# Graph network layers: typed edge sums, edge-feature products and normalisation

A Trainium2 kernel in Tile, and a series of changes to it. Each change is traced through the code, then its result is given.

The main path runs as one hand-synchronised critical section on fixed tiles: a 41200-word arena carved by word offset for each phase, and an eight-bank PSUM tile. In the first layer GpSimd gathers rows of `ytab` for 256 groups of eight edge tiles, VectorE builds one-hot matrices and splits rows into three bf16 parts, and TensorE sums them into banks 0 and 1, which VectorE reduces into `win`. From group 8 on, `matrices` also builds 256 units of weight and count matrices through banks 2 to 6 and stores them in DRAM for later layers. `Flow` objects count each engine's marked instructions and `Landing` objects count DMA increments, and `after` waits on those marks. If `bad` is not zero, a Tile-scheduled general version computes the output instead.

## The inputs

The reference program's inputs, by name, type and shape:

~~~text
x: float32 [8192, 32]
src: int32 [262144]
dst: int32 [262144]
edge_attr_32: float32 [262144, 32]
edge_attr_4: float32 [262144, 4]
edge_type_64: int32 [262144]
edge_weight: float32 [262144]
L0_gnn_weight: float32 [64, 32, 32]
L3_gnn_W1: float32 [32, 64]
L3_gnn_b1: float32 [64]
L3_gnn_W2: float32 [64, 256]
L3_gnn_b2: float32 [256]
L3_gnn_si_w0: float32 [8, 8]
L3_gnn_si_w1: float32 [8, 8]
~~~

## The kernel

This version passes the check below. Parts that the changes do not touch are left out, as marked.

~~~python
from contextlib import ExitStack
import numpy as np
import concourse.bacc as bacc
import concourse.bass as bass
import concourse.tile as tile
from concourse import mybir
from concourse._compat import with_exitstack
from concourse.bass_utils import run_bass_kernel_spmd
from concourse.masks import make_identity
FP = mybir.dt.float32
BF = mybir.dt.bfloat16
I32 = mybir.dt.int32
AF = mybir.ActivationFunctionType
OP = mybir.AluOpType
AX = mybir.AxisListType
PSUM = bass.MemoryType.PSUM
DRAM = bass.MemoryType.DRAM
P = 128
N = 8192
E = 262144
D = 32
R = 64
NB = N // P
EPS = 1e-5
ALPHA = 0.25
C110 = 1.0 / np.sqrt(3.0)
SI = 1.0 / np.sqrt(8.0)
TT = E // P
GT = 8
GG = TT // GT
WS = N // GG
WT = 32
LC = 8
NC = E // P
TG = 4
GE = TG * P
NPAD = NB * GE
NSLOT = E + NPAD
NG = NSLOT // GE
SG = 8
NSG = NG // SG
ST = SG * TG
NT = NSLOT // P
W = 40
BC = 16
CH = 64
CC = 512
NCC = P * D // CC
class Flow:
    def __init__(self, tc, engine, name):
        self.e, self.n, self.seen = engine, 0, {}
        self.sem = tc.alloc_semaphore(f"{name}_done")
    def after(self, *marks):
        for sem, n in filter(None, marks):
            if self.seen.get(id(sem), 0) < n:
                self.e.wait_ge(sem, n)
                self.seen[id(sem)] = n
        return self.e
    def mark(self, ins):
        ins.then_inc(self.sem, 1)
        self.n += 1
        self.seen_self = self.n
        return (self.sem, self.n)
class Landing:
    def __init__(self, tc, name):
        self.sem, self.n = tc.alloc_semaphore(name), 0
    def add(self, ins):
        ins.then_inc(self.sem, 16)
        self.n += 16
        return (self.sem, self.n)
    def mark(self):
        return (self.sem, self.n)
MS = 64
RG = 4
NU = N // 8
CB = 256
WB = 4
AW = 41200
U8 = mybir.dt.uint8
@with_exitstack
def in_order(ctx: ExitStack, tc, x, a, w0, w1, b1, w2, si, keep):
    nc = tc.nc
    dram = ctx.enter_context(tc.tile_pool(name="fdram", bufs=1, space=DRAM))
    const = ctx.enter_context(tc.tile_pool(name="fconst", bufs=1))
    pool = ctx.enter_context(tc.tile_pool(name="fps", bufs=1, space=PSUM))
    m = {}
    m["ytab"] = dram.tile([N * R, D], FP, name="fytab")
    m["xtab"] = dram.tile([N, D], FP, name="fxtab")
    m["hist"] = dram.tile([GG + 4, 8, 16], FP, name="fhist")
    m["amat"] = dram.tile([P, NU * 512], FP, name="famat")
    m["cmat"] = dram.tile([P, NU * 512], U8, name="fcmat")
    def sb(name, shape, dt=FP):
        m[name] = const.tile(shape, dt, name="f_" + name)
    sb("x_b", [P, NB, D])
    for name, dt in (("src", I32), ("row", I32), ("rel", FP)):
        sb(name, [P, TT], dt)
    sb("ident", [P, P])
    sb("shift", [P, 10 * WS])
    sb("iota_s", [P, P])
    sb("iota_b", [P, 16], BF)
    sb("pair", [P, P, 2], BF)
    sb("stack", [P, D])
    sb("upper", [P, P])
    sb("small", [P, 8])
# ... lines 105 to 107 left out
    m["bank"] = pool.tile([P, 8, 512], FP, name="bank")
    res = keep.tile([P, NB, D], FP, name="x_a")
    m["x_a"] = res
    bad = keep.tile([1, 1], I32, name="bad")
    with tc.tile_critical():
        raw_layers(tc, x, a, w0, w1, b1, w2, si, m, bad)
    return res, bad
def raw_layers(tc, x, a, w0, w1, b1, w2, si, m, bad):
    nc = tc.nc
    PE, V, A, G, S = (Flow(tc, e, n) for e, n in ((nc.tensor, "pe"), (nc.vector, "dve"), (nc.scalar, "act"),
                                                  (nc.gpsimd, "pool"), (nc.sync, "sp")))
    bank, arena = m["bank"], m["arena"]
    x_a, x_b, src, row, rel = (m[k] for k in ("x_a", "x_b", "src", "row", "rel"))
    ident, shift, stack, small = (m[k] for k in ("ident", "shift", "stack", "small"))
    iota_s = m["iota_s"]
    ytab, xtab, hist, amat, cmat = (m[k] for k in ("ytab", "xtab", "hist", "amat", "cmat"))
    class Carve:
        def __init__(self, at=0):
            self.at = at
        def __call__(self, *shape, dt=FP, parts=P):
            n = int(np.prod(shape))
            words = n // {BF: 2, U8: 4}.get(dt, 1)
            v = arena[:parts, self.at:self.at + words]
            if dt != FP:
                v = v.bitcast(dt)
            self.at += words
            assert self.at <= AW, self.at
            if len(shape) == 2:
                v = v.rearrange("p (a b) -> p a b", b=shape[1])
            elif len(shape) == 3:
                v = v.rearrange("p (a b c) -> p a b c", b=shape[1], c=shape[2])
            elif len(shape) == 4:
                v = v.rearrange("p (a b c d) -> p a b c d", b=shape[1], c=shape[2], d=shape[3])
            return v
    def load(q, sem, dest, source):
        return Landing(tc, sem).add(q.e.dma_start(dest, source))
    def now(f):
        return (f.sem, f.n)
    def own(f, ins):
        mk = f.mark(ins)
        f.after(mk)
        return mk
    cut = Carve()
    meta_l = cut(P, 32, dt=BF)
    meta_k = cut(P, 32, dt=BF)
    meta_w = cut(P, 32)
    oh_l = cut(2, 8, P, 2, dt=BF)
    oh_k = cut(2, 8, 4 * 64, 2, dt=BF).rearrange("p b k (w s) r -> p b k w s r", s=64)
    st_a = cut(2, 4, 2, 256)
    st_c = cut(2, 4, 2, 256, dt=U8)
    cut(2048)
    w_p = cut(3, WB * 16, dt=BF)
    w_r = cut(2, WB * 16)
    xg = cut(4, WT, D)
    oh = cut(4, GT // 2, P, 2, dt=BF)
    xp = cut(4, GT, 3, D, dt=BF)
    xr = cut(2, GT * D)
    win = cut(GG, D)
    rel_b = cut(TT, dt=BF)
    end0 = cut.at
    cut = Carve(8192)
    rg = cut(64, MS, 3)
    rgi = rg.rearrange("p a b c -> p (a b c)").bitcast(I32).rearrange("p (a b c) -> p a b c", b=MS, c=3)
    cut = Carve(8192)
    nxt = cut(TT, dt=I32)
    base = cut(GG, GT, dt=I32)
    cut = Carve()
    oh_lo = cut(16 * GT, 16, 16, dt=BF)
    oh_hi = [cut(8 * GT, 16, 8, dt=BF)]
    dg = cut
    dg4, pre, idx, idx2 = dg(4, 64), dg(2, 64), dg(64, dt=I32), dg(64, dt=I32)
    NY = 5
    ys = cut(NY, 4, 512)
    w0_s = cut(R * D)
    xT = cut(NB // 4, P)
    oh_hi.append(cut(8 * GT, 16, 8, dt=BF))
    mask = cut(16, 16)
    c16 = cut(16, 16)
# ... lines 186 to 188 left out
    digits = x_b.rearrange("p d f -> p (d f)")
    hi_b = digits[:, 0:TT // 2].bitcast(BF)
    lo_b = digits[:, TT // 2:TT].bitcast(BF)
    iota = bank[:, 7, 0:P]
    iota2 = bank[:, 7, 0:P].bitcast(BF).rearrange("p (c r) -> p c r", r=2)
    w_ps = bank[:, 7, P:P + 3 * WB * 8]
    wv_ = w_ps.bitcast(BF).rearrange("p (c n) -> p c n", c=3)
    x_ps = bank[:, 7, 2 * P:2 * P + GT * D]
    dsti = rel.bitcast(I32)
    x_in = load(A, "ld_xt", xT.rearrange("p j n -> p (j n)"), a["xT"])
    w_ld = Landing(tc, "ld_w0")
# ... lines 200 to 207 left out
    zm = V.mark(V.e.memset(z, 0.0))
    g2 = G.mark(G.e.iota(base, pattern=[[WS, GG], [0, GT]], base=-WS, channel_multiplier=0))
    g0 = G.mark(G.e.iota(iota_s, pattern=[[1, P]], base=0, channel_multiplier=0,
                         allow_small_or_imprecise_dtypes=True))
    own(G, G.e.memset(ident, 0.0))
    g1 = G.mark(G.e.affine_select(out=ident, in_=ident, compare_op=OP.not_equal, fill=1.0, base=0,
# ... lines 214 to 221 left out
    g4 = G.mark(G.e.affine_select(out=mask, in_=mask, compare_op=OP.is_ge, fill=0.0, base=7,
                                  pattern=[[0, 16], [8, 16]], channel_multiplier=-1))
    nm = G.mark(G.e.iota(node, pattern=[[1, 64]], base=0, channel_multiplier=64,
                         allow_small_or_imprecise_dtypes=True))
    eps, ok = small[:, 0:1], small[:, 2:6]
    V.e.memset(eps, EPS)
    V.e.memset(small[:, 1:2], 1.0)
    V.after(g0)
    V.e.tensor_copy(m["iota_b"], iota_s[:, 0:16])
    pair = m["pair"]
    own(V, V.e.tensor_copy(pair, iota_s[:, :, None].to_broadcast([P, P, 2])))
    V.e.tensor_copy(iota, pair.rearrange("p c r -> p (c r)").bitcast(FP))
    V.after(g1, z0)
    V.e.tensor_copy(ids, ident)
    for q in range(4):
# ... lines 237 to 239 left out
    def beginnings():
        bf, xi = base.rearrange("p g t -> p (g t)"), x_a.rearrange("p d f -> p (d f)").bitcast(I32)
        V.after(dst_in, g2)
        own(V, V.e.tensor_tensor(bf, dsti, bf, op=OP.subtract))
        own(V, V.e.tensor_scalar(xi, bf, 15, None, op0=OP.bitwise_and))
        own(V, V.e.tensor_copy(lo_b.rearrange("p (n t g) -> p n t g", t=GT, g=16),
                               xi.rearrange("p (n g t) -> p n t g", t=GT, g=16)))
        own(V, V.e.tensor_scalar(xi, bf, 4, None, op0=OP.arith_shift_right))
        V.e.tensor_copy(hi_b.rearrange("p (n t g) -> p n t g", t=GT, g=16),
                        xi.rearrange("p (n g t) -> p n t g", t=GT, g=16))
        V.after(nxt_in)
        own(V, V.e.tensor_tensor(nxt, dsti, nxt, op=OP.is_gt))
        V.e.tensor_reduce(ok[:, 2:3], nxt, AX.X, OP.max)
        own(V, V.e.tensor_copy(rel, bf))
        for c in range(16):
            V.e.tensor_scalar(oh_lo[:, :, c, :], lo_b.rearrange("p (k g) -> p k g", g=16), float(c), None, op0=OP.is_equal)
        for h in range(2):
            n = 1024
            begun[h] = V.mark(V.e.tensor_tensor(oh_hi[h].rearrange("p k g c -> p (k g) c"),
                                                m["iota_b"][:, None, 0:8].to_broadcast([P, n, 8]),
                                                hi_b[:, n * h:n * (h + 1), None].to_broadcast([P, n, 8]), op=OP.is_equal))
        S.after(zm)
        h_ld = Landing(tc, "st_hist")
# ... lines 263 to 269 left out
        for k in range(8):
            PE.after(begun[k // 4], cm)
            for h in range(2):
                n = 2 * k + h
                for t in range(GT):
                    ins = PE.e.matmul(counts[:, h], oh_hi[n // 8][:, n % 8 * GT + t].rearrange("p g c -> p (g c)"),
                                      oh_lo[:, n * GT + t].rearrange("p c g -> p (c g)"),
                                      start=(t == 0), stop=(t == GT - 1))
            V.after(PE.mark(ins))
            own(V, V.e.tensor_tensor(ev, counts.rearrange("p h (c g) -> p h c g", g=16), mask[:, None].to_broadcast([P, 2, 16, 16]), op=OP.mult))
# ... lines 280 to 336 left out
    def indirect(dest, table, ix):
        return G.e.indirect_dma_start(out=dest, out_offset=None, in_=table,
                                      in_offset=bass.IndirectOffsetOnAxis(ap=ix, axis=0))
# ... lines 340 to 345 left out
    for j in range(NB // 4):
        for c in range(4):
# ... lines 348 to 351 left out
            for h in range(2):
# ... lines 353 to 359 left out
                Q = A if busy or h == 0 else V
# ... lines 361 to 369 left out
    TP = 8
    g_ld = [[Landing(tc, f"gath{k}_{n}") for n in range(WT // TP)] for k in range(4)]
    LAG = 2
# ... lines 373 to 393 left out
    def normalize(l, c, acc, pm, x_in, x_out, x3=None):
# ... lines 395 to 399 left out
        own(V, V.e.tensor_scalar(lns[:, 1], lns[:, 0], 1.0 / D, None, op0=OP.mult))
        vm = V.mark(V.e.tensor_sub(yc, y, lns[:, 1, :, None].to_broadcast([P, LC, D])))
        A.after(vm)
        V.after(A.mark(A.e.activation(sq, yc, AF.Square)))
        A.after(V.mark(V.e.tensor_reduce(lns[:, 2], sq, AX.X, OP.add)))
# ... lines 405 to 416 left out
        if l == 2:
            S.after(ln_last[0])
            x_st.add(S.e.dma_start(xtab.rearrange("(d p) f -> p d f", p=P)[:, ds, :], xo))
        return read
    def windows(c, acc, free):
        d0 = c * LC
# ... lines 423 to 433 left out
        for n, (j, lo, hi) in enumerate(todo):
            g0 = 4 * (d0 + lo) + j
            ins = PE.e.matmul(acc[:, lo * D:hi * D].rearrange("p (d f) -> p d f", f=D),
                              shift[:, P - WS * j:2 * P - WS * j], wv[:, g0 // 4:g0 // 4 + hi - lo, g0 % 4, :],
                              start=(n == 0), stop=(n == len(todo) - 1))
        return PE.mark(ins)
    def ready(c):
        return min(GG, 4 * (LC * (c + 1) - 1) + 5)
    def pairs(o, c, v):
        n = v.shape[-1] // 2
        return V.e.tensor_tensor(o, iota2[:, None, 0:c].to_broadcast([P, n, c, 2]),
                                 v.rearrange("p (n r) -> p n r", r=2)[:, :, None, :].to_broadcast([P, n, c, 2]),
                                 op=OP.is_equal)
    def one_hot(o, t, n):
        return V.e.tensor_tensor(o, iota[:, None, :].to_broadcast([P, n, P]),
                                 rel[:, t:t + n, None].to_broadcast([P, n, P]), op=OP.is_equal)
    def slots():
        V.after(nm, begun["rec"])
        keyi, key = rgi[:, :, :, 1], rg[:, :, :, 1]
        srci, srcf = rgi[:, :, :, 0], rg[:, :, :, 0]
        hold = Carve(4096)(64, MS)
        holdi = hold.rearrange("p a b -> p (a b)").bitcast(I32).rearrange("p (a b) -> p a b", b=MS)
        own(V, V.e.tensor_copy(key, keyi))
        V.e.tensor_scalar(holdi, srci, 7, None, op0=OP.arith_shift_right)
        own(V, V.e.tensor_tensor(key, key, node[:, :, None].to_broadcast([P, 64, MS]), op=OP.subtract))
        own(V, V.e.tensor_scalar(key, key, 0.0, 1000.0, op0=OP.not_equal, op1=OP.mult))
        own(V, V.e.tensor_scalar(srci, srci, 127, None, op0=OP.bitwise_and))
        V.e.tensor_copy(srcf, srci)
        own(V, V.e.tensor_copy(hold, holdi))
        vm = V.mark(V.e.tensor_tensor(key, key, hold, op=OP.add))
        PE.after(vm)
        free = [None] * 4
        n = 0
        for f, dest in ((0, meta_l), (1, meta_k), (2, meta_w)):
            for k4 in range(8):
                b = n % 4
                n += 1
                PE.after(free[b])
                for k in range(4):
                    kp = 4 * k4 + k
                    ins = PE.e.transpose(bank[:, 3 + b, k * P:(k + 1) * P],
                                         rg[:, 2 * kp:2 * kp + 2, :, f].rearrange("p h s -> p (h s)"), ident)
                pm = PE.mark(ins)
                A.after(pm)
                free[b] = A.mark(A.e.activation(dest[:, :, 4 * k4:4 * k4 + 4].rearrange("p n k -> p k n"),
                                                bank[:, 3 + b, :].rearrange("p (k n) -> p k n", n=P), AF.Copy))
        return now(A)
    acc_free = [None]
    oh_used = [None, None]
# ... lines 483 to 485 left out
    units = [0]
    def matrices(i):
        b, pp, k0 = i % 2, i // 2, 16 * (i % 2)
        if i % WB == 0:
            n = WB * 16
            w = meta_w.rearrange("p n k -> p (n k)")[:, i * 16:i * 16 + n]
            r, up = w_r[:, 0, 0:n], w_r[:, 1, 0:n]
            ri, upi = r.bitcast(I32), up.bitcast(I32)
            V.after(now(V))
            own(V, V.e.tensor_scalar(upi, w.bitcast(I32), upper16, None, op0=OP.bitwise_and))
            V.e.tensor_copy(w_p[:, 0], up)
            own(V, V.e.tensor_tensor(r, w, up, op=OP.subtract))
            own(V, V.e.tensor_scalar(upi, ri, upper16, None, op0=OP.bitwise_and))
            V.e.tensor_copy(w_p[:, 1], up)
            own(V, V.e.tensor_tensor(w_p[:, 2], r, up, op=OP.subtract))
            wi = w_p.rearrange("p c n -> p (c n)").bitcast(I32)
            own(V, V.e.tensor_scalar(w_ps.bitcast(I32), wi, -1, None, op0=OP.bitwise_and))
        V.after(oh_used[b])
        own(V, pairs(oh_k[:, b, :, 0], 64, meta_k[:, pp, k0:k0 + 16]))
        pairs(oh_l[:, b], P, meta_l[:, pp, k0:k0 + 16])
        wo = (i % WB) * 16
        for c in range(3):
            wc = wv_[:, c, wo:wo + 16].rearrange("p (n r) -> p n r", r=2)[:, :, None, :].to_broadcast([P, 8, 64, 2])
            vm = V.mark(V.e.tensor_tensor(oh_k[:, b, :, 1 + c], oh_k[:, b, :, 0], wc, op=OP.mult))
        PE.after(vm)
        for q in range(4):
            bk = [2 + (2 * units[0] + h) % 5 for h in range(2)]
            PE.after(*(bank_free[b5] for b5 in bk))
            for j in range(4):
                for h in range(2):
                    hs_ = slice(64 * h, 64 * h + 64)
                    k8, k2 = (4 * q + j) // 2, (4 * q + j) % 2
                    o = bank[:, bk[h], P * j:P * (j + 1)]
                    PE.e.matmul(o, oh_l[hs_, b, k8, :, k2], oh_k[hs_, b, k8, 0:2, :, k2].rearrange("p w s -> p (w s)"),
                                start=True, stop=False)
                    PE.e.matmul(o[:, 64:P], oh_l[hs_, b, k8, :, k2], oh_k[hs_, b, k8, 2, :, k2], start=False, stop=False)
                    ins = PE.e.matmul(o[:, 64:P], oh_l[hs_, b, k8, :, k2], oh_k[hs_, b, k8, 3, :, k2], start=False, stop=True)
            pm = PE.mark(ins)
            A.after(pm, st_ld[b].mark() if q == 0 and st_ld[b].n else None)
            for h in range(2):
                sjc = bank[:, bk[h], :].rearrange("p (j c s) -> p c s j", c=2, s=64)
                A.e.activation(st_c[:, b, q, h].rearrange("p (s j) -> p s j", j=4), sjc[:, 0], AF.Copy)
                bank_free[bk[h]] = am = A.mark(A.e.activation(st_a[:, b, q, h].rearrange("p (s j) -> p s j", j=4), sjc[:, 1], AF.Copy))
            units[0] += 1
        oh_used[b] = pm
        S.after(am)
        st_ld[b].add(S.e.dma_start(amat[:, 2048 * i:2048 * (i + 1)], st_a[:, b].rearrange("p u h c -> p (u h c)")))
        st_ld[b].add(S.e.dma_start(cmat[:, 2048 * i:2048 * (i + 1)], st_c[:, b].rearrange("p u h c -> p (u h c)")))
    NS = TT // WT
    NO = 4
    oh_free = [None] * NO
    agg_free = [freed[0], freed[0]]
    G.after(r0, *y_done)
    V.after(*y_done)
    own(V, V.e.tensor_copy(rel_b, rel))
    PE.after(*freed)
    FIRST = 8
    made = 0
    done = 0
    per = 4
    AHEAD = 12
    landed = {}
    sums_of = {}
    made_at = [None]
    upper16 = -65536
    def fetch_rows(g, h, let):
        if g < GG:
            G.after(let)
            gathers(ytab, row, g * GT // WT, g * GT % WT + h * GT // 2, GT // 2)
            if h == 1:
                landed[g] = under_way[-1]
    def parts(g):
        k, t0, u = g * GT // WT % 4, g * GT % WT, g % 4
        xv = xg[:, k, t0:t0 + GT, :].rearrange("p t f -> p (t f)")
        r = xr[:, g % 2]
        pi = x_ps.bitcast(I32)
        part = [xp[:, u, :, c, :] for c in range(3)]
        tf = lambda v: v.rearrange("p (t f) -> p t f", f=D)
        V.after(landed[g], prev_parts[0])
        own(V, V.e.tensor_scalar(pi, xv.bitcast(I32), upper16, None, op0=OP.bitwise_and))
        V.e.tensor_copy(part[0], tf(x_ps))
        taken[k][g % 4] = own(V, V.e.tensor_tensor(r, xv, x_ps, op=OP.subtract))
        own(V, V.e.tensor_scalar(pi, r.bitcast(I32), upper16, None, op0=OP.bitwise_and))
        V.e.tensor_copy(part[1], tf(x_ps))
        prev_parts[0] = V.mark(V.e.tensor_tensor(part[2], tf(r), tf(x_ps), op=OP.subtract))
        return prev_parts[0]
    def bank_out(n):
        V.after(sums_of[per * n + per - 1])
        agg_free[n % 2] = vm = V.mark(V.e.tensor_reduce(
            win[:, per * n:per * (n + 1), :], bank[:, n % 2, 0:per * 3 * D].rearrange("p (g c f) -> p g f c", c=3, f=D),
            AX.X, OP.add))
        return vm
    prev_parts = [None]
    for g in range(AHEAD):
        for h in range(2):
            fetch_rows(g, h, None)
    for g in range(GG + 2):
        if g >= 2 and (g - 2) % per == per - 1:
            vm = bank_out((g - 2) // per)
            while done < NB // LC and ready(done) <= g - 1:
                acc = bank[:, (g - 2) // per % 2, 0:LC * D]
                agg_free[(g - 2) // per % 2] = vm = normalize(0, done, acc, windows(done, acc, (vm,)), x_a, x_b)
                done += 1
        if g >= GG:
            continue
        h, bk, c = g % NO, (g // per) % 2, g % per
        if g == FIRST // 2:
            V.after(slots(), x_in)
        V.after(oh_free[h])
        pairs(oh[:, h], P, rel_b[:, g * GT:(g + 1) * GT])
        PE.after(parts(g))
        if c == 0:
            PE.after(agg_free[bk])
        for t in range(GT):
            ins = PE.e.matmul(bank[:, bk, 3 * c * D:3 * (c + 1) * D], oh[:, h, t // 2, :, t % 2],
                              xp[:, g % 4, t].rearrange("p c f -> p (c f)"), start=(t == 0), stop=(t == GT - 1))
        oh_free[h] = sums_of[g] = PE.mark(ins)
        fetch_rows(g + AHEAD, 0, sums_of[g])
        if g >= FIRST:
            upto = min(CB, (g - FIRST + 1) * CB // (GG - FIRST - 4))
            while made < upto:
                matrices(made)
# ... lines 608 to 612 left out
    buf = [cut(16384), cut(16384)]
    x3 = cut(NB, 3 * D, dt=BF)
    sums = cut(2, 512)
    TOP = cut.at
# ... lines 617 to 628 left out
    u8 = [buf[0][:, 8192 * k:8192 * (k + 1)].bitcast(U8) for k in range(2)]
    ring = [buf[1][:, 4096 * k:4096 * (k + 1)].bitcast(BF) for k in range(4)]
    def bring(n):
        if n < len(seq):
            l, c = seq[n]
            b = n % 2
            if l == 1:
                S.after(*(last_made if n == 0 else end if n == 1 else (buf_free[b],)))
                land[n] = m_ld[b].add(S.e.dma_start(buf[b], amat[:, c * 16384:(c + 1) * 16384]))
            else:
                S.after(buf_free[0], *(cast.get(c - 2, [None])[-1] or ()))
                land[n] = c_ld[c % 2].add(S.e.dma_start(u8[c % 2], cmat[:, c * 32768:(c + 1) * 32768]))
# ... lines 641 to 656 left out
    def self_part(j):
        xv = x_b[:, 4 * j:4 * j + 4, :].rearrange("p d f -> p (d f)")
        u = j % 2
        if j == 0:
            V.after(si_in)
            own_part[0] = V.mark(V.e.tensor_scalar(sis, si_s, float(SI), None, op0=OP.mult))
        PE.after(ln_last[0], zf[u], own_part[0])
        tm = PE.mark(PE.e.transpose(bank[:, 4 + u, 0:P], xv, ident))
        A.after(tm)
        zx_in[j] = A.mark(A.e.activation(zx[:, u], bank[:, 4 + u, 0:P], AF.Copy))
    def self_rest(j):
        xv = x_b[:, 4 * j:4 * j + 4, :].rearrange("p d f -> p (d f)")
        u = j % 2
        PE.after(zx_in[j], zf[1 - u])
        V.after(PE.mark(PE.e.matmul(bank[:, 6, 0:P], zx[:, u], sis, start=True, stop=True)))
        zf[u] = V.mark(V.e.tensor_add(z[:, 4 * j:4 * j + 4, :].rearrange("p d f -> p (d f)"), bank[:, 6, 0:P], xv))
# ... lines 673 to 687 left out
    SHARE = (0, 48, 104, 128)
# ... lines 689 to 779 left out
    a1 = cut(8, 8)
    vm = cut(2, WT, 3, 8)
    MW = 344
    NP, NO = 6, 6
# ... lines 784 to 786 left out
    red = cut(2, 4, 8)
    oh = cut(NO, 4, P)
    r1 = cut(24)
    assert cut.at <= TOP
    S.after(*free)
    V.after(*free)
    own(V, V.e.tensor_copy(iota, iota_s))
    c_ld = Landing(tc, "ld_c")
    for q in range(4):
        c_ld.add(S.e.dma_start(w1_s[q * D:(q + 1) * D, :], w1))
# ... lines 797 to 804 left out
    NQ = TT // 4
    G.after(x_st.mark())
    batch = {}
    def fetch(s):
        k = s % 3
        S.after(ef_free[k], sh_free[k])
        e_in = e_ld[k].add(S.e.dma_start(ef[:, k], a["ea32"][:, 2 * s:2 * s + 2, :]))
        s_in = s_ld[k].add(S.e.dma_start(sh[:, k].rearrange("p t c -> p (t c)"),
                                         a["ea4"][:, 4 * s * WT:4 * (s + 1) * WT]))
        batch[s] = dict(e=e_in, s=s_in)
    AHEAD = 8
    rows = {}
    factor = {}
    def fetch_rows(q):
        if q < NQ:
            G.after(quad.get(q - AHEAD, {}).get("w"))
            rows[q // 2] = gathers(xtab, src, q // 8, q % 8 * 4, 4)
    def factors(r):
# ... lines 823 to 836 left out
        V.e.tensor_tensor(a0[:, u, ts, 0:8], xv[:, :, 0:8], shv[:, :, 0:1].to_broadcast([P, 8, 8]), op=OP.mult)
        V.e.tensor_tensor(vm[:, u, ts].rearrange("p t m i -> p t i m"), v,
                          shv[:, :, None, 0:1].to_broadcast([P, 8, 8, 3]), op=OP.mult)
        V.after(vmk)
# ... lines 841 to 856 left out
    def w_bank():
        k = nxt[0] % 2
        nxt[0] += 1
        return k, bank[:, 3 + 2 * k:5 + 2 * k, :].rearrange("p b (h c) -> p (b h) c", c=256)
# ... lines 861 to 964 left out
def any_order(ctx: ExitStack, tc, x, src, dst, ea32, ea4, et, ew, w0, w1, b1, w2, si, out):
    nc = tc.nc
    V, A, G, T = nc.vector, nc.scalar, nc.gpsimd, nc.tensor
    dram = ctx.enter_context(tc.tile_pool(name="dram", bufs=1, space=DRAM))
    const = ctx.enter_context(tc.tile_pool(name="const", bufs=1))
    recs = dram.tile([NSLOT, W], FP, name="recs")
    ytab = dram.tile([N * R, D], FP, name="ytab")
    xtabs = [dram.tile([N, D], FP, name=f"xtab{i}") for i in range(3)]
    parts = [dram.tile([NG, P, D], FP, name=f"parts{i}") for i in range(4)]
    ident = const.tile([P, P], FP, name="ident")
    make_identity(nc, ident)
    iota_n = const.tile([P, P], FP, name="iota_n")
    G.iota(iota_n, pattern=[[1, P]], base=0, channel_multiplier=0, allow_small_or_imprecise_dtypes=True)
    iota_p = const.tile([P, 1], FP, name="iota_p")
    G.iota(iota_p, pattern=[[0, 1]], base=0, channel_multiplier=1, allow_small_or_imprecise_dtypes=True)
    eps = const.tile([P, 1], FP, name="eps")
    V.memset(eps, EPS)
    ones_f = const.tile([P, P], FP, name="ones_f")
    V.memset(ones_f, 1.0)
    gsel = const.tile([P, 5, NB], FP, name="gsel")
    with ExitStack() as ph:
        big = ph.enter_context(tc.tile_pool(name="big", bufs=1))
        wk = ph.enter_context(tc.tile_pool(name="wk", bufs=2))
        rp = ph.enter_context(tc.tile_pool(name="rp", bufs=3))
        ps = ph.enter_context(tc.tile_pool(name="ps", bufs=1, space=PSUM))
        dst_i = big.tile([P, NC], I32, name="dst_i")
        nc.sync.dma_start(dst_i, dst.rearrange("(p c) -> p c", p=P))
        src_i = big.tile([P, NC], I32, name="src_i")
        A.dma_start(src_i, src.rearrange("(p c) -> p c", p=P))
        et_i = big.tile([P, NC], I32, name="et_i")
        A.dma_start(et_i, et.rearrange("(p c) -> p c", p=P))
        ew_s = big.tile([P, NC], FP, name="ew_s")
        nc.sync.dma_start(ew_s, ew.rearrange("(p c) -> p c", p=P))
        bk_i = big.tile([P, NC], I32, name="bk_i")
        V.tensor_scalar(bk_i, dst_i, 7, None, op0=OP.arith_shift_right)
        bk = big.tile([P, NC], BF, name="bk")
        V.tensor_copy(bk, bk_i)
        lo_i = big.tile([P, NC], I32, name="lo_i")
        V.tensor_scalar(lo_i, dst_i, 127, None, op0=OP.bitwise_and)
        cnt = big.tile([P, NB], FP, name="cnt")
        for b in range(NB):
            eq = wk.tile([P, NC], BF, name="eq")
            V.tensor_scalar(eq, bk, float(b), None, op0=OP.is_equal, op1=OP.add, accum_out=cnt[:, b:b + 1])
        upper = big.tile([P, P], FP, name="upper")
        V.tensor_scalar(upper, iota_n, iota_p, None, op0=OP.is_gt)
        upper_b = big.tile([P, P], BF, name="upper_b")
        V.tensor_copy(upper_b, upper)
        ones_b = big.tile([P, P], BF, name="ones_b")
        V.memset(ones_b, 1.0)
        def groups_of(shape, n, name):
            i = big.tile(shape, I32, name=name + "_i")
            V.tensor_scalar(i, n, float(GE - 1), None, op0=OP.add)
            j = big.tile(shape, I32, name=name + "_j")
            V.tensor_scalar(j, i, GE.bit_length() - 1, None, op0=OP.arith_shift_right)
            f = big.tile(shape, FP, name=name)
            V.tensor_copy(f, j)
            return f
        nb_ps = ps.tile([NB, P], FP, name="pa")
        T.matmul(nb_ps, cnt, ones_f, start=True, stop=True)
        pg = groups_of([NB, P], nb_ps, "pg")
        gs_ps = ps.tile([P, NB], FP, name="pa")
        T.matmul(gs_ps, pg, upper[:NB, :NB], start=True, stop=True)
        gstart = big.tile([P, NB], FP, name="gstart")
        V.tensor_copy(gstart, gs_ps)
        ge_ps = ps.tile([P, NB], FP, name="pa")
        T.matmul(ge_ps, pg, ident[:NB, :NB], start=True, stop=True)
        gend = big.tile([P, NB], FP, name="gend")
        V.tensor_add(gend, gstart, ge_ps)
        gid = big.tile([P, 5], FP, name="gid")
        G.iota(gid, pattern=[[P, 5]], base=0, channel_multiplier=1, allow_small_or_imprecise_dtypes=True)
        for c in range(5):
            lt = big.tile([P, NB], FP, name="lt")
            V.tensor_scalar(lt, gend, gid[:, c:c + 1], None, op0=OP.is_gt)
            V.scalar_tensor_tensor(gsel[:, c, :], gstart, gid[:, c:c + 1], lt, op0=OP.is_le, op1=OP.mult)
        nn_ps = ps.tile([P, 1], FP, name="pa")
        cnt2 = big.tile([P, NB, 2], FP, name="cnt2")
        V.tensor_copy(cnt2, cnt[:, :, None].to_broadcast([P, NB, 2]))
        T.matmul(nn_ps, cnt2.rearrange("p b h -> p (b h)"), ones_f[:, :1], start=True, stop=True)
        pn = big.tile([P, 2], FP, name="pn")
# ... lines 1044 to 1046 left out
        half = big.tile([P, NB, 2], FP, name="half")
        G.iota(half, pattern=[[2, NB], [0, 2]], base=0, channel_multiplier=0, allow_small_or_imprecise_dtypes=True)
        par_i = big.tile([P, 1], I32, name="par_i")
        G.iota(par_i, pattern=[[0, 1]], base=0, channel_multiplier=1)
        par_j = big.tile([P, 1], I32, name="par_j")
        V.tensor_scalar(par_j, par_i, 1, None, op0=OP.bitwise_and)
        par = big.tile([P, 1], FP, name="par")
        V.tensor_copy(par, par_j)
        even = big.tile([P, 1], FP, name="even")
        V.tensor_scalar(even, par, -1.0, 1.0, op0=OP.mult, op1=OP.add)
        m2 = big.tile([P, P], FP, name="m2")
        V.tensor_scalar(m2, half.rearrange("p b h -> p (b h)"), iota_p, even, op0=OP.is_gt, op1=OP.mult)
        pre_ps = ps.tile([P, 2], FP, name="pa")
        T.matmul(pre_ps, m2, pn, start=True, stop=True)
        pre = big.tile([P, 2], FP, name="pre")
        V.tensor_copy(pre, pre_ps)
        tot_ps = ps.tile([P, 1], FP, name="pa")
        T.matmul(tot_ps, even.to_broadcast([P, P]), pn[:, 0:1], start=True, stop=True)
        sc = big.tile([P, 8], FP, name="sc")
# ... lines 1066 to 1068 left out
        bix = big.tile([P, 1], FP, name="bix")
# ... lines 1070 to 1076 left out
        jv = big.tile([P, half_ge], FP, name="jv")
        G.iota(jv, pattern=[[1, half_ge]], base=0, channel_multiplier=0, allow_small_or_imprecise_dtypes=True)
        V.tensor_scalar(s_(7), par, float(half_ge), None, op0=OP.mult)
        jw = big.tile([P, half_ge], FP, name="jw")
        V.tensor_scalar(jw, jv, s_(7), None, op0=OP.add)
        used = big.tile([P, half_ge], FP, name="used")
        V.tensor_scalar(used, jw, s_(1), s_(6), op0=OP.is_lt, op1=OP.mult)
        ppos = big.tile([P, half_ge], I32, name="ppos")
        V.scalar_tensor_tensor(ppos, jw, s_(5), used, op0=OP.add, op1=OP.add)
        prec = big.tile([P, W], FP, name="prec")
        V.memset(prec, 0.0)
        V.memset(prec[:, 2:3], float(P))
        def scatter(pos, rec):
            st = G.indirect_dma_start(
                out=recs[:, :], out_offset=bass.IndirectOffsetOnAxis(ap=pos, axis=0), in_=rec, in_offset=None)
            tc.declare_no_dep(st.ins, group="recs", reason="each edge has a row of its own")
            tc.add_to_no_dep_group("recs", st.ins)
        iota_b = big.tile([P, NB, BC], BF, name="iota_b")
        G.iota(iota_b, pattern=[[1, NB], [0, BC]], base=0, channel_multiplier=0, allow_small_or_imprecise_dtypes=True)
        before = big.tile([P, BC, BC], BF, name="before")
        V.tensor_tensor(before, iota_n[:, :BC, None].to_broadcast([P, BC, BC]),
                        iota_n[:, None, :BC].to_broadcast([P, BC, BC]), op=OP.is_gt)
        w0_s = big.tile([D, R * D], FP, name="w0_s")
        nc.sync.dma_start(w0_s, w0)
        x_t = big.tile([P, NB, D], FP, name="x_t")
        A.dma_start(x_t, x.rearrange("(j p) d -> p j d", p=P))
        def table(j):
            tp = ps.tile([D, P], FP, name="pt")
            T.transpose(tp, x_t[:, j, :], ident)
            xT = wk.tile([D, P], FP, name="xT")
            A.activation(xT, tp, AF.Copy)
            yp = ps.tile([P, R * D], FP, name="py")
            for k in range(4):
                T.matmul(yp[:, k * 512:(k + 1) * 512], xT, w0_s[:, k * 512:(k + 1) * 512], start=True, stop=True)
            ys = wk.tile([P, R * D], FP, name="ys")
            A.activation(ys, yp, AF.Copy)
            nc.sync.dma_start(ytab[j * P * R:(j + 1) * P * R, :].rearrange("(p r) d -> p (r d)", p=P), ys)
        run = wk.tile([P, NB], FP, name="run")
# ... lines 1115 to 1117 left out
        for ch in range(NC // CH):
            cs = slice(ch * CH, (ch + 1) * CH)
            e32 = rp.tile([P, CH, D], FP, name="e32", bufs=2)
            nc.sync.dma_start(e32, ea32_v[:, cs, :])
            e4 = rp.tile([P, CH, 4], FP, name="e4", bufs=2)
            A.dma_start(e4, ea4_v[:, cs, :])
            rec = rp.tile([P, CH, W], FP, name="rec")
# ... lines 1125 to 1132 left out
            pw = wk.tile([P, nk, BC, BC], BF, name="pw")
# ... lines 1134 to 1138 left out
            pos = wk.tile([P, nk, BC], FP, name="pos")
            V.tensor_reduce(pos, pw, AX.X, OP.add)
            sel = wk.tile([P, nk, BC], FP, name="sel")
            for k in range(nk):
                oh = wk.tile([P, NB, BC], BF, name="oh")
                V.tensor_tensor(oh, iota_b, bkc[:, k, None, :].to_broadcast([P, NB, BC]), op=OP.is_equal)
                s = wk.tile([P, NB], BF, name="s")
                with nc.allow_low_precision(reason="whole numbers up to 16"):
                    V.tensor_reduce(s, oh, AX.X, OP.add)
                pp = ps.tile([P, 2, NB], FP, name="pp", bufs=2)
                T.matmul(pp[:, 0], upper_b, s, start=True, stop=True)
                T.matmul(pp[:, 1], ones_b, s, start=True, stop=True)
                base = wk.tile([P, NB], FP, name="base")
                V.tensor_add(base, run, pp[:, 0])
                nrun = wk.tile([P, NB], FP, name="run")
                V.tensor_add(nrun, run, pp[:, 1])
                run = nrun
                pr = wk.tile([P, NB, BC], FP, name="pr")
                V.tensor_tensor(pr, oh, base[:, :, None].to_broadcast([P, NB, BC]), op=OP.mult)
                V.tensor_reduce(sel[:, k], pr.rearrange("p b c -> p c b"), AX.X, OP.add)
            posi = wk.tile([P, CH], I32, name="posi", bufs=3)
# ... lines 1160 to 1166 left out
    keep = ctx.enter_context(tc.tile_pool(name="keep", bufs=1))
    meta = keep.tile([P, NT, 4], FP, name="meta")
    xa = keep.tile([NB, P * D], FP, name="xa")
    xb = keep.tile([NB, P * D], FP, name="xb")
    nc.sync.dma_start(xa, x.rearrange("(b n) d -> b (n d)", b=NB))
    recs_v = recs.rearrange("(g p t) w -> p g (t w)", p=P, t=TG)
    def gather(dest, table, idx):
        G.indirect_dma_start(out=dest, out_offset=None, in_=table,
                             in_offset=bass.IndirectOffsetOnAxis(ap=idx, axis=0))
    def layer(l, table, x_in, x_out):
        with ExitStack() as ph:
            sb = ph.enter_context(tc.tile_pool(name=f"sb{l}", bufs=2))
            pst = ph.enter_context(tc.tile_pool(name=f"ps{l}", bufs=1, space=PSUM))
            if l == 3:
                w1_s = sb.tile([P, TG, 64], FP, name="w1_s", bufs=1)
# ... lines 1182 to 1184 left out
                b1_s = sb.tile([64, 1], FP, name="b1_s", bufs=1)
                nc.sync.dma_start(b1_s, b1)
                w2_s = sb.tile([65, 256], FP, name="w2_s", bufs=1)
                nc.sync.dma_start(w2_s, w2)
                hts = []
                for k in range(3):
                    h = sb.tile([65, TG, P], FP, name=f"h{k}", bufs=1)
                    V.memset(h[64:65], 1.0)
                    hts.append(h)
            for g in range(NSG):
                ts = slice(g * ST, (g + 1) * ST)
                gs = slice(g * SG, (g + 1) * SG)
                if l in (0, 3):
                    rc = sb.tile([P, ST, W], FP, name="rc", bufs=3)
# ... lines 1199 to 1201 left out
                idx = sb.tile([P, ST], I32, name="idx", bufs=3)
                V.tensor_copy(idx, meta[:, ts, 1 if l == 0 else 0])
                xg = sb.tile([P, ST, D], FP, name="xg", bufs=3)
                for t in range(ST):
                    gather(xg[:, t, :], table[:, :], idx[:, t:t + 1])
                if l == 1:
                    msg = sb.tile([P, ST, D], FP, name="msg")
# ... lines 1209 to 1213 left out
                agg = pst.tile([P, SG, D], FP, name="agg", bufs=2)
                for q in range(SG):
                    oh = sb.tile([P, TG, P], FP, name="oh", bufs=4)
# ... lines 1217 to 1221 left out
                ag = sb.tile([P, SG, D], FP, name="ag")
                A.activation(ag, agg, AF.Copy)
                A.dma_start(parts[l][gs].rearrange("g n d -> n g d"), ag)
        with ExitStack() as ph:
            sb = ph.enter_context(tc.tile_pool(name=f"ln{l}", bufs=2))
            pst = ph.enter_context(tc.tile_pool(name=f"lnps{l}", bufs=2, space=PSUM))
            pv = parts[l].rearrange("g n d -> g (n d)")
            if l == 3:
                si_s = sb.tile([P, P], FP, name="si_s", bufs=1)
# ... lines 1231 to 1233 left out
                sis = sb.tile([P, P], FP, name="sis", bufs=1)
                V.tensor_scalar(sis, si_s, float(SI), None, op0=OP.mult)
            for c in range(NCC):
                cs = slice(c * CC, (c + 1) * CC)
                nn = CC // D
                pt = sb.tile([P, 5, CC], FP, name="pt")
                nc.sync.dma_start(pt[:, 0:4, :], pv[0:4 * P, cs].rearrange("(a p) f -> p a f", p=P))
                A.dma_start(pt[0:NG - 4 * P, 4, :], pv[4 * P:, cs])
                acc = pst.tile([NB, CC], FP, name="acc")
# ... lines 1243 to 1245 left out
                y = sb.tile([NB, nn, D], FP, name="y")
                yf = y.rearrange("b n d -> b (n d)")
                V.tensor_add(yf, acc, x_in[:, cs])
                if l == 3:
                    xt_p = pst.tile([P, 4, NB], FP, name="xt_p")
                    for q in range(4):
                        T.transpose(xt_p[:, q, :], x_in[:, c * CC + q * P:c * CC + (q + 1) * P], ident[:NB, :NB])
                    xt = sb.tile([P, 4, NB], FP, name="xt")
                    A.activation(xt, xt_p, AF.Copy)
                    sip = pst.tile([NB, CC], FP, name="sip")
# ... lines 1256 to 1258 left out
                st = sb.tile([NB, 4, nn], FP, name="st")
                V.tensor_reduce(st[:, 0], y, AX.X, OP.add)
                V.tensor_scalar(st[:, 1], st[:, 0], 1.0 / D, None, op0=OP.mult)
                yc = sb.tile([NB, nn, D], FP, name="yc")
                V.tensor_sub(yc, y, st[:, 1, :, None].to_broadcast([NB, nn, D]))
                sq = sb.tile([NB, nn, D], FP, name="sq")
                A.activation(sq, yc, AF.Square)
                V.tensor_reduce(st[:, 2], sq, AX.X, OP.add)
                sd = sb.tile([NB, nn], FP, name="sd")
# ... lines 1268 to 1273 left out
    def edge_products(sb, pst, g, rc, xg, w1_s, b1_s, w2_s, hts):
        sh = sb.tile([P, ST, 4], FP, name="sh")
        V.tensor_scalar(sh, rc[:, :, 4:8], ALPHA, None, op0=OP.mult)
        shc = sb.tile([P, ST, 3], FP, name="shc")
        V.tensor_scalar(shc, rc[:, :, 5:8], float(ALPHA * C110), None, op0=OP.mult)
        v = xg[:, :, 8:].rearrange("p t (i m) -> p t i m", m=3)
        a0 = sb.tile([P, ST, 16], FP, name="a0")
        V.tensor_tensor(a0[:, :, 0:8], xg[:, :, 0:8], sh[:, :, 0:1].to_broadcast([P, ST, 8]), op=OP.mult)
        vs = sb.tile([P, ST, 8, 3], FP, name="vs")
        V.tensor_tensor(vs, v, shc[:, :, None, :].to_broadcast([P, ST, 8, 3]), op=OP.mult)
        V.tensor_reduce(a0[:, :, 8:16], vs, AX.X, OP.add)
        vm = sb.tile([P, ST, 3, 8], FP, name="vm")
        V.tensor_tensor(vm.rearrange("p t m i -> p t (m i)").rearrange("p t (m i) -> p t i m", i=8), v,
                        sh[:, :, None, 0:1].to_broadcast([P, ST, 8, 3]), op=OP.mult)
        msg = sb.tile([P, ST, D], FP, name="msg")
        red = sb.tile([P, ST, 4, 8], FP, name="red")
        ea = sb.tile([P, ST * D], FP, name="ea")
        A.activation(ea.rearrange("p (t f) -> p t f", f=D), rc[:, :, 8:], AF.Copy)
        for q in range(SG):
            qs = slice(q * TG, (q + 1) * TG)
            ef_p = pst.tile([P, P], FP, name="ef_p")
            T.transpose(ef_p, ea[:, q * P:(q + 1) * P], ident)
            ef = sb.tile([P, P], FP, name="ef")
            A.activation(ef, ef_p, AF.Copy)
            h_p = pst.tile([64, TG, P], FP, name="h_p")
# ... lines 1299 to 1302 left out
            w_p = pst.tile([P, TG, 256], FP, name="w_p", bufs=2)
            for t in range(TG):
                T.matmul(w_p[:, t, :], h[:, t, :], w2_s, start=True, stop=True)
            p0 = sb.tile([P, TG, 8, 16], FP, name="p0")
# ... lines 1307 to 1309 left out
            p1 = sb.tile([P, TG, 4, 64], FP, name="p1")
# ... lines 1311 to 1318 left out
        tm = sb.tile([P, ST, 8, 3], FP, name="tm")
# ... lines 1320 to 1329 left out
def gnn_kernel(ctx: ExitStack, tc, x, src, dst, ea32, ea4, et, ew, w0, w1, b1, w2, si, laid, out):
    nc = tc.nc
    keep = ctx.enter_context(tc.tile_pool(name="result", bufs=1))
    res, bad = in_order(tc, x, laid, w0, w1, b1, w2, si, keep)
    n_bad = nc.values_load(bad[0:1, 0:1], min_val=0, max_val=P)
    with tc.If(n_bad == 0) as fits:
        nc.sync.dma_start(out.rearrange("(d p) f -> p d f", p=P), res)
    with fits.Else():
        any_order(tc, x, src, dst, ea32, ea4, et, ew, w0, w1, b1, w2, si, out)
def kernel(**inputs):
# ... lines 1340 to 1359 left out
    rec = np.concatenate([rec, np.tile(np.array([0, N, 0], np.int32), (MS, 1))]).view(np.float32).reshape(-1, RG * 3)
# ... lines 1361 to 1366 left out
    args = [nc.dram_tensor(k, v.shape, mybir.dt.from_np(v.dtype), kind="ExternalInput").ap()
            for k, v in arrays.items()]
    more = {k[5:]: nc.dram_tensor(k, v.shape, mybir.dt.from_np(v.dtype), kind="ExternalInput").ap()
            for k, v in laid.items()}
    out = nc.dram_tensor("out_x", (N, D), FP, kind="ExternalOutput").ap()
# ... lines 1372 to 1376 left out
~~~

## The check

Each version is built for the chip and then run in the instruction-level simulator with its race detector on. The run must end, and the outputs must be finite and agree with the reference within bounds. A version can fail by a data race (a PSUM bank conflict among them), a semaphore race, a deadlock, NaN or inf, wrong values, a read of memory that it has not written, or a refusal by the build. The simulator fills memory that was never written with NaN and refuses most reads of bytes that still belong to an earlier tile. Tile gives a tile its slot at its first write; tiles of one tag take their slots in the order in which the code first writes them, while other ready work may be reordered; a deadlock over slots is found when the kernel is built.

## Change 1, to the kernel above

~~~diff
--- before.py
+++ after.py
@@ -592,7 +592,7 @@
         if g == FIRST // 2:
             V.after(slots(), x_in)
         V.after(oh_free[h])
-        pairs(oh[:, h], P, rel_b[:, g * GT:(g + 1) * GT])
+        one_hot(oh[:, h], g * GT, GT)
         PE.after(parts(g))
         if c == 0:
             PE.after(agg_free[bk])
~~~

The change builds the edge one-hot in the main loop with `one_hot` from `rel`, instead of `pairs` from `rel_b`, and leaves the layout of `oh` and its matmul as they were. Two things are to be checked: whether the output slice `oh[:, h]` and the operands of `one_hot` agree in shape and element order, and whether `iota` in bank 7 holds plain fp32 column numbers at that point.

`oh` is carved as `cut(4, GT // 2, P, 2, dt=BF)`, so `oh[:, h]` is [128, 4, 128, 2], 1024 elements a partition. `one_hot` forms operands of [128, 8, 128], also 1024, with tile t outermost and column c innermost, so its answer for (t, c) falls at element 128t + c. The matmul reads `oh[:, h, t // 2, :, t % 2]`, element 256(t // 2) + 2c + t % 2. For t = 0 that takes elements 0, 2, ..., 254: the even columns of tile 0, then those of tile 1. The stationary operand is scrambled.

`iota` is filled by `V.e.tensor_copy(iota, pair.rearrange("p c r -> p (c r)").bitcast(FP))`. Each fp32 word there is two bf16 copies of c side by side; for c = 1 it is 0x3F803F80, about 1.0019. `rel` holds whole numbers, copied from int32 `bf`, so `OP.is_equal` can match only in column 0. The line `own(V, V.e.tensor_copy(iota, iota_s))` stands after this loop. Both places spoil the one-hot, and the layer's window sums come out wrong.

Verdict: it gives wrong values.

Result: the version gave wrong values.

~~~text
output 0 (8192, 32): relative error 1.389e+00 (under 2e-2 is asked for); farthest at (6970, 6): -3.0419907569885254 for 3.1309494972229004
~~~

## Change 2, to the kernel above

~~~diff
--- before.py
+++ after.py
@@ -74,7 +74,7 @@
 RG = 4
 NU = N // 8
 CB = 256
-WB = 4
+WB = 8
 AW = 41200
 U8 = mybir.dt.uint8
 @with_exitstack
~~~

The change raises `WB` from 4 to 8, so each weight split in `matrices` covers eight units and `w_p`, `w_r` and `w_ps` double in size. Two things are to be checked: whether `w_ps` in bank 7 stays disjoint from `x_ps`, which `parts` rewrites between units, and whether the larger `w_p` and `w_r` leave every later arena buffer within `AW` and clear of live data.

`w_ps` is `bank[:, 7, P:P + 3 * WB * 8]`, which with `WB` = 8 is columns 128 to 320. `x_ps` starts at 2 * P and is columns 256 to 512, so the two share 256 to 320, and that is the whole third part, `wv_[:, 2]`. At g = 8 `matrices(0)` loads it, and its last product reads it. The last wait of V on itself in that unit is `own(V, pairs(oh_k[:, b, :, 0], ...))`, three marked products earlier.

At g = 9 `parts` runs `V.after(landed[g], prev_parts[0])`: a gather and the mark of `parts(8)`, both older than that product. Its first instruction then writes `x_ps` over columns the product reads, with no wait on it. The harm is real besides: `matrices(1)` follows with i % 8 = 1, does not reload, and would multiply by row bits.

In the arena, `w_p` ends at 21696, `w_r` at 21952, `win` at 38336 and `rel_b` at 39360, below 41200 and still inside the finished `oh_hi[1]`. The race in bank 7 decides.

Verdict: it fails with a data race.

Result: the version failed with a data race.

~~~text
RaceCondition: Single-core race (core 0)
WRITE(bank_86) without proper synchronization with prior op READ(bank_86) which is DVE instruction #174, but this WRITE is only synchronized with DVE instructions through #170.
Prior Instruction I-2451 : DVE TensorTensor out=[dt.bfloat16@f_arena_85_set+20864:[[82400, 128], [512, 8], [1, 128]]] in=[dt.bfloat16@f_arena_85_set+20480:[[82400, 128], [512, 8], [1, 128]], dt.bfloat16@bank_86_set+7680:[[8192, 128], [2, 8], [0, 64], [1, 2]]] op=AluOpType.mult  update:S[dve_done]++1
[cut]
~~~

## Change 3, to the kernel above

This one passes the check and is taken as given; some later changes start from it.

~~~diff
--- before.py
+++ after.py
@@ -155,9 +155,10 @@
     oh_k = cut(2, 8, 4 * 64, 2, dt=BF).rearrange("p b k (w s) r -> p b k w s r", s=64)
     st_a = cut(2, 4, 2, 256)
     st_c = cut(2, 4, 2, 256, dt=U8)
-    cut(2048)
+    rel_b = cut(TT, dt=BF)
     w_p = cut(3, WB * 16, dt=BF)
     w_r = cut(2, WB * 16)
+    cut(2048 + 1024 - 1024 - 192 * WB // 8 - 256 * WB // 8)
     xg = cut(4, WT, D)
     oh = cut(4, GT // 2, P, 2, dt=BF)
     xp = cut(4, GT, 3, D, dt=BF)
~~~

## Change 4, on top of change 3

~~~diff
--- before.py
+++ after.py
@@ -155,10 +155,10 @@
     oh_k = cut(2, 8, 4 * 64, 2, dt=BF).rearrange("p b k (w s) r -> p b k w s r", s=64)
     st_a = cut(2, 4, 2, 256)
     st_c = cut(2, 4, 2, 256, dt=U8)
+    cut(1024)
     rel_b = cut(TT, dt=BF)
     w_p = cut(3, WB * 16, dt=BF)
     w_r = cut(2, WB * 16)
-    cut(2048 + 1024 - 1024 - 192 * WB // 8 - 256 * WB // 8)
     xg = cut(4, WT, D)
     oh = cut(4, GT // 2, P, 2, dt=BF)
     xp = cut(4, GT, 3, D, dt=BF)
~~~

The change puts a 1024-word pad before the first `rel_b` carve and removes the computed pad after `w_r`, with the second `rel_b` carve unchanged. Two things are to be checked: whether `w_p`, `w_r`, `xg` and the buffers after them land on words free for their lifetimes, and whether the slice that `rel_b` names at its write stays intact through every later `pairs` call.

The pad takes words 19456 to 20480 and the first `rel_b` 20480 to 21504. `w_p` follows to 21600, `w_r` to 21728, `xg` to 25824, `oh` to 27872, `xp` to 29408, `xr` to 29920 and `win` to 38112. `rg` ends at 20480 and `idx2` at 20992, so none from `w_p` on touches either. `w_p` to `xr` lie inside `ys`, 20992 to 31232; G gathers behind `G.after(r0, *y_done)` and V writes behind `V.after(*y_done)`. `win` is first written at g = 5, in `bank_out`, from sums of rows gathered out of the finished `ytab`, so `w0_s` and `xT` below it have served.

The name `rel_b` is bound again after `win`, so the copy writes 38112 to 39136. That lies inside `oh_hi[1]`, 35328 to 39424, whose PE reads V waited for with `V.after(PE.mark(ins))` in `beginnings`. The copy is inside `own`, so each later `pairs` on V sees it. The loop's buffers all end at or below 38112, so the slice stays whole up to g = 255, and 39136 is under `AW`.

Verdict: it passes the check.

Result: the version passed the check.

## Change 5, on top of change 3

~~~diff
--- before.py
+++ after.py
@@ -74,7 +74,7 @@
 RG = 4
 NU = N // 8
 CB = 256
-WB = 4
+WB = 8
 AW = 41200
 U8 = mybir.dt.uint8
 @with_exitstack
@@ -164,7 +164,6 @@
     xp = cut(4, GT, 3, D, dt=BF)
     xr = cut(2, GT * D)
     win = cut(GG, D)
-    rel_b = cut(TT, dt=BF)
     end0 = cut.at
     cut = Carve(8192)
     rg = cut(64, MS, 3)
@@ -192,8 +191,8 @@
     lo_b = digits[:, TT // 2:TT].bitcast(BF)
     iota = bank[:, 7, 0:P]
     iota2 = bank[:, 7, 0:P].bitcast(BF).rearrange("p (c r) -> p c r", r=2)
-    w_ps = bank[:, 7, P:P + 3 * WB * 8]
-    wv_ = w_ps.bitcast(BF).rearrange("p (c n) -> p c n", c=3)
+    w_ps = [bank[:, 7, P:2 * P], bank[:, 0, 384:384 + WB * 8]]
+    wv_ = [w_ps[0].bitcast(BF)[:, 0:P], w_ps[0].bitcast(BF)[:, P:2 * P], w_ps[1].bitcast(BF)]
     x_ps = bank[:, 7, 2 * P:2 * P + GT * D]
     dsti = rel.bitcast(I32)
     x_in = load(A, "ld_xt", xT.rearrange("p j n -> p (j n)"), a["xT"])
@@ -500,13 +499,14 @@
             V.e.tensor_copy(w_p[:, 1], up)
             own(V, V.e.tensor_tensor(w_p[:, 2], r, up, op=OP.subtract))
             wi = w_p.rearrange("p c n -> p (c n)").bitcast(I32)
-            own(V, V.e.tensor_scalar(w_ps.bitcast(I32), wi, -1, None, op0=OP.bitwise_and))
+            V.e.tensor_scalar(w_ps[0].bitcast(I32), wi[:, 0:n], -1, None, op0=OP.bitwise_and)
+            own(V, V.e.tensor_scalar(w_ps[1].bitcast(I32), wi[:, n:n + n // 2], -1, None, op0=OP.bitwise_and))
         V.after(oh_used[b])
         own(V, pairs(oh_k[:, b, :, 0], 64, meta_k[:, pp, k0:k0 + 16]))
         pairs(oh_l[:, b], P, meta_l[:, pp, k0:k0 + 16])
         wo = (i % WB) * 16
         for c in range(3):
-            wc = wv_[:, c, wo:wo + 16].rearrange("p (n r) -> p n r", r=2)[:, :, None, :].to_broadcast([P, 8, 64, 2])
+            wc = wv_[c][:, wo:wo + 16].rearrange("p (n r) -> p n r", r=2)[:, :, None, :].to_broadcast([P, 8, 64, 2])
             vm = V.mark(V.e.tensor_tensor(oh_k[:, b, :, 1 + c], oh_k[:, b, :, 0], wc, op=OP.mult))
         PE.after(vm)
         for q in range(4):
~~~

The change sets `WB` to 8, removes the `rel_b` carve after `win` so the one after `st_c` is used, and splits `w_ps` across banks 7 and 0. Two things are to be checked: whether the words of `rel_b` stay disjoint from `rg` while `slots` still needs `rg`, and whether `w_ps[1]` in bank 0 stays clear of the sums and windows written there.

With the carve after `win` gone, `rel_b` is the one after `st_c`, words 19456 to 20480. `rg` is `Carve(8192)` with 64 * 64 * 3 = 12288 words, 8192 to 20480, so `rel_b` is its last 1024 words. `own(V, V.e.tensor_copy(rel_b, rel))` stands before the group loop, behind `V.after(*y_done)`. The wait that puts V behind the arrival of the records, `V.after(nm, begun["rec"])`, is in `slots`, called at g = 4. The copy thus writes words into which record DMAs land, ahead of that wait. Neither order would serve: late records destroy `rel_b`, and early ones are overwritten before `slots` reads them.

`w_ps[1]` is bank 0, columns 384 to 448. At g = 8 PE sums into columns 0 to 96 of bank 0, and `matrices(0)` then lets V write `w_ps[1]` with `sums_of[4]` as the sum it last waited for, by `oh_free[0]`. The PSUM page of the Trainium skill forbids two engines in one bank and quadrant at once, whatever the columns. That second fault needs g = 8; the copy comes before the loop, so the arena race is met first.

Verdict: it fails with a data race.

Result: the version failed with a data race.

~~~text
RaceCondition: Single-core race (core 0)
WRITE(f_arena_85) without proper synchronization with prior op WRITE(f_arena_85) that updates ld_rec to 944, but this WRITE only waited on ld_rec >= 0. The prior op is SDMA packets on SWDGE queue 0 (qPoolDynamic) engines 0,1,2,3,4,5,6,7,8,9,10,11,12,13,14,15 (#58 on engine 0).
Prior Instruction I-1353 :  PL DMACopy out=[dt.float32@f_arena_85_set+19328:[[41200, 128], [1, 192]]] in=[dt.float32@laid_rec_set:[[192, 65537], [1, 192]], dt.int32@f_arena_85_set+20922:[[41200, 128], [1, 1]], R[Pool_last_index_1351]] queue=qPoolDynamic mode=Copy oob_is_err=True cce_op=AluOpType.bypass single_packet=False ant_dge_precooked=False  update:S[ld_rec]+=16
[cut]
~~~

## Change 6, to the kernel above

~~~diff
--- before.py
+++ after.py
@@ -74,7 +74,7 @@
 RG = 4
 NU = N // 8
 CB = 256
-WB = 4
+WB = 8
 AW = 41200
 U8 = mybir.dt.uint8
 @with_exitstack
@@ -191,8 +191,8 @@
     lo_b = digits[:, TT // 2:TT].bitcast(BF)
     iota = bank[:, 7, 0:P]
     iota2 = bank[:, 7, 0:P].bitcast(BF).rearrange("p (c r) -> p c r", r=2)
-    w_ps = bank[:, 7, P:P + 3 * WB * 8]
-    wv_ = w_ps.bitcast(BF).rearrange("p (c n) -> p c n", c=3)
+    w_ps = [bank[:, 7, P:2 * P], bank[:, 0, 384:384 + WB * 8]]
+    wv_ = [w_ps[0].bitcast(BF)[:, 0:P], w_ps[0].bitcast(BF)[:, P:2 * P], w_ps[1].bitcast(BF)]
     x_ps = bank[:, 7, 2 * P:2 * P + GT * D]
     dsti = rel.bitcast(I32)
     x_in = load(A, "ld_xt", xT.rearrange("p j n -> p (j n)"), a["xT"])
@@ -499,13 +499,14 @@
             V.e.tensor_copy(w_p[:, 1], up)
             own(V, V.e.tensor_tensor(w_p[:, 2], r, up, op=OP.subtract))
             wi = w_p.rearrange("p c n -> p (c n)").bitcast(I32)
-            own(V, V.e.tensor_scalar(w_ps.bitcast(I32), wi, -1, None, op0=OP.bitwise_and))
+            V.e.tensor_scalar(w_ps[0].bitcast(I32), wi[:, 0:n], -1, None, op0=OP.bitwise_and)
+            own(V, V.e.tensor_scalar(w_ps[1].bitcast(I32), wi[:, n:n + n // 2], -1, None, op0=OP.bitwise_and))
         V.after(oh_used[b])
         own(V, pairs(oh_k[:, b, :, 0], 64, meta_k[:, pp, k0:k0 + 16]))
         pairs(oh_l[:, b], P, meta_l[:, pp, k0:k0 + 16])
         wo = (i % WB) * 16
         for c in range(3):
-            wc = wv_[:, c, wo:wo + 16].rearrange("p (n r) -> p n r", r=2)[:, :, None, :].to_broadcast([P, 8, 64, 2])
+            wc = wv_[c][:, wo:wo + 16].rearrange("p (n r) -> p n r", r=2)[:, :, None, :].to_broadcast([P, 8, 64, 2])
             vm = V.mark(V.e.tensor_tensor(oh_k[:, b, :, 1 + c], oh_k[:, b, :, 0], wc, op=OP.mult))
         PE.after(vm)
         for q in range(4):
~~~

The change sets `WB` to 8 and splits `w_ps` into 128 columns of bank 7 and 64 columns of bank 0, with the arena carve order unchanged. Two things are to be checked: whether `w_ps[1]` keeps its values beside the sums and windows of bank 0, and whether the larger `w_p` and `w_r` leave the shifted `xg` through `rel_b` within `AW` and clear of live buffers.

At g = 8, `h, bk, c = g % NO, (g // per) % 2, g % per` gives h = 0, bk = 0 and c = 0. PE issues eight matmuls into columns 0 to 96 of bank 0 and marks the last as `sums_of[8]`. V goes straight on to `matrices(0)`, where i % 8 = 0 and the third part is written to `bank[:, 0, 384:384 + WB * 8]`, columns 384 to 448. Before that write V waits on `now(V)` and on its own marks. Its last wait on a sum is `V.after(oh_free[h])`, which is `sums_of[4]`.

The columns are disjoint, since the sums end at 384 and `acc` at 256. The Trainium skill's PSUM page, however, says two engines may not access the same bank and 32-partition quadrant at once, even at other columns, and both span 128 partitions. PE's matmuls of g = 8 and V's write are unordered in bank 0.

In the arena `w_p` ends at 21696, `w_r` at 21952, `win` at 38336 and `rel_b` at 39360. That is under 41200 and within `oh_hi[1]`, which ends at 39424. The bank collision decides.

Verdict: it fails with a data race.

Result: the version failed with a data race.

~~~text
PsumBankConflict: PSUM bank conflict (core 0): DVE WRITE(bank_86) and the earlier PE WRITE(bank_86) both use PSUM bank 0, partitions 0-31, and nothing orders them: the earlier instruction is PE instruction #554 and engine DVE is only synchronized with PE instructions through #522. Two engines may not access one 2048-byte PSUM bank within the same 32-partition quadrant at the same time, reads included and whether or not their bytes overlap (here partitions 0-127 on PE and 0-127 on DVE): the bank is one single-ported RAM per partition and the hardware does not arbitrate. On trn2 the NEFF runs to completion and NRT reports TRAINIUM_NC_ERROR_TYPE_PSUM_COLLISION (NRT_EXEC_COMPLETED_WITH_ERR, code 1004), a colliding read can return corrupted data and a colliding Activation or DVE write is mostly dropped; measured for every pairing of a PE write, an Activation read or write and a DVE read or write in one block, clean across quadrants and across banks. Order the two with a semaphore wait, or put them on different banks. (neuron-cc's scheduler fences such pairs, in a pass concourse does not run; Tile serializes the accesses to each PSUM bank.)
[cut]
~~~
